# A change to a kernel

A Trainium2 kernel in raw Bass. Each change is traced through the code before it is run; then its result is given, and at the end why.

## The inputs

From the reference program:

~~~python
kernel_name = 'mk_xattn_seq_d1_seqx_r8_c16d22'
~~~

The reference program's inputs, by name, type and shape:

~~~text
x: float32 [128, 64, 128]
ctx_1024: float32 [128, 64, 128]
mask_BxS2_ff1: float32 [128, 64]
L0_xattn_w_q: float32 [128, 1024]
L0_xattn_w_k: float32 [128, 1024]
L0_xattn_w_v: float32 [128, 1024]
L0_xattn_w_r: float32 [128, 1024]
L0_xattn_mlp_w: float32 [1024, 128]
L0_xattn_u1: float32 [1, 16, 1, 64]
L0_xattn_u2: float32 [1, 16, 1, 64]
L0_xattn_R: float32 [128, 128]
L0_xattn_ln_gamma: float32 [128]
L0_xattn_ln_beta: float32 [128]
~~~

## The kernel

This version passes the check below. Parts that the changes do not touch are left out, as marked.

~~~python
from contextlib import ExitStack
import concourse.bass as bass
from concourse import mybir
def xattn_program(nc, x, h, mask, w_q, w_k, w_v, w_r, mlp_w, u1, u2, R, gamma, beta, out):
    F32, F32R = mybir.dt.float32, mybir.dt.float32r
    ALU = mybir.AluOpType
    ACT = mybir.ActivationFunctionType
    AX = mybir.AxisListType
    B, SEG, MODEL = x.shape
    TOT = h.shape[1]
    NH, D = u1.shape
    XR, HR = SEG // NH, TOT // NH
    NB = NH * D // D
    NC = NB // 2
    PAIRS = B // 2
    HP = PAIRS // 2
    GP = 4
    GROUPS = PAIRS // GP
    BANK = 512
    HALF = 64
    SHRINK = 2.0**-40
# ... lines 22 to 74 stand in the diff
        def sem(name):
            return ctx.enter_context(nc.semaphore(name))
        wq = sb("wq", [128, NC * 128])
        wqT = sb("wqT", [128, NC, MODEL])
        wk_hi, wk_lo = sb("wk_hi", [128, NC * 128], F32R), sb("wk_lo", [128, NC * 128], F32R)
        wv_hi, wv_lo = sb("wv_hi", [128, NC * 128], F32R), sb("wv_lo", [128, NC * 128], F32R)
        mlp = sb("mlp", [128, NC, MODEL])
# ... lines 82 to 85 left out
        gamma_b, beta_b = sb("gamma_b", [128, MODEL]), sb("beta_b", [128, MODEL])
        ident = sb("ident", [128, 128])
        u1s, u2T = sb("u1s", [128, NH]), sb("u2T", [128, NH])
        mask_i = sb("mask_i", [128, PAIRS])
# ... lines 90 to 92 left out
        x_res = sb("x_res", [128, XR * MODEL])
        xT = sb("xT", [128, XR * B])
        xT_hi, xT_lo = sb("xT_hi", [128, XR * B], F32R), sb("xT_lo", [128, XR * B], F32R)
        hT_hi, hT_lo = sb("hT_hi", [128, HR * B], F32R), sb("hT_lo", [128, HR * B], F32R)
# ... lines 97 to 100 left out
        pos_in = [sb(f"pos_in{k}", [128, GP * TOT]) for k in range(4)]
        val_in = [sb(f"val_in{k}", [128, 2, GP, D]) for k in range(4)]
        prob = [sb(f"prob{k}", [128, GP * TOT]) for k in range(4)]
        probT = [sb(f"probT{k}", [128, GP, 128]) for k in range(2)]
        least = sb("least", [128, 4, GP])
        shift = sb("shift", [128, 4, GP])
        total = sb("total", [128, 4, GP])
        inverse = sb("inverse", [128, 4, GP])
        weight = sb("weight", [128, 4, GP])
        attT = sb("attT", [128, NC, XR, B])
        y = sb("y", [128, XR * MODEL])
        stats, mean_var = sb("stats", [128, XR, 6]), sb("mean_var", [128, XR, 2])
        rstd = sb("rstd", [128, XR])
        psum = ctx.enter_context(nc.psum_tensor("psum", [128, 8, BANK], F32))
# ... lines 115 to 121 stand in the diff
        wk_raw, wv_raw, wr_raw = (kT[0][:, k * 1024:(k + 1) * 1024] for k in range(3))
        R_tok = kT[0][:, 3072:3200]
        u1_rows, u2_rows = kT[0][0:NH, 3200:3328], kT[0][0:NH, 3328:3456]
        mask_tok = kT[0][:, 3456:3520]
        wr_twice = kT[1][:, 0:2048]
        RT = kT[1][:, 2048:2176]
        u2r_row = kT[1][0:1, 0:NH * TOT]
        setup_loaded = sem("setup_loaded")
        gammas_loaded = sem("gammas_loaded")
        ident_zero, ident_ready = sem("ident_zero"), sem("ident_ready")
        pool_fills, dve_fills = sem("pool_fills"), sem("dve_fills")
        weights_high, weights_split = sem("weights_high"), sem("weights_split")
        setup_products, setup_copied = sem("setup_products"), sem("setup_copied")
        u2r_stored = sem("u2r_stored")
        x_loaded, h_loaded, u2r_loaded, res_loaded = sem("x_loaded"), sem("h_loaded"), sem("u2r_loaded"), sem("res_loaded")
        diag_ready, u1_ready = sem("diag_ready"), sem("u1_ready")
        job_done, job_act, job_dve = sem("job_done"), sem("job_act"), sem("job_dve")
        pos_stored, val_stored = [sem(f"pos_stored{k}") for k in range(4)], [sem(f"val_stored{k}") for k in range(4)]
        pos_loaded, val_loaded = [sem(f"pos_loaded{k}") for k in range(4)], [sem(f"val_loaded{k}") for k in range(4)]
        scores_done, scores_added, scores_marked = sem("scores_done"), sem("scores_added"), sem("scores_marked")
        least_done, shift_done, exp_done = sem("least_done"), sem("shift_done"), sem("exp_done")
        inverse_done, weight_done, prob_done = sem("inverse_done"), sem("weight_done"), sem("prob_done")
        transposed, probT_done, values_done = sem("transposed"), sem("probT_done"), sem("values_done")
        att_act, att_dve = sem("att_act"), sem("att_dve")
        stats_done, aggr_done = sem("stats_done"), sem("aggr_done")
        norm_steps, y_stored = sem("norm_steps"), sem("y_stored")
        NORM_STEPS = 6
        SETUP_LOADS = 11
        x_rows = x.rearrange("b s m -> b (s m)")
        h_rows = h.rearrange("b s m -> b (s m)")
        out_rows = out.rearrange("b s m -> b (s m)")
        def rows(array, n, width):
            return array[:, bass.ds(n * width, width)]
        def key_cols(g, half, c, e):
            view = kT[g][HALF * half:HALF * (half + 1), :].rearrange("k (p t c e) -> k p t c e", t=HR, c=NC, e=2)
# ... lines 157 to 161 left out
        def att_cols(g, half, f):
            b = HALF * half + GP * g
            return attT[HALF * f:HALF * (f + 1), :, :, b:b + GP].rearrange("k a s b -> k b s a")
        def att_from(half, f):
            view = att_bank[HALF * half:HALF * (half + 1), 0:GP * SEG].rearrange("k (b s a f) -> k b s a f", b=GP, s=XR, f=2)
            return view[:, :, :, :, f]
# ... lines 168 to 171 left out
        def _(sp):
# ... lines 173 to 175 left out
                (u1_rows[:, 0:D], u1), (u1_rows[:, D:2 * D], u1), (u2_rows[:, 0:D], u2), (u2_rows[:, D:2 * D], u2),
                (mask_tok, mask),
            ]
            for dst, src in loads:
# ... lines 180 to 186 stand in the diff
            def load_u2r(n):
                sp.dma_start(u2r[:, 0:TOT], u2r_dram[0:1, bass.ds(n * TOT, TOT)].partition_broadcast(128)).then_inc(u2r_loaded, 16)
            def store_jobs(n, slots, jobs):
                for at, _, kind, what in jobs:
                    if kind == "pos":
                        s, ag = what
                        k = s + XR * ag
                        sp.wait_ge(job_dve, dve_before(n) + count(slots, ON_DVE, at + 1))
                        dst = pos_dram[bass.ds(n + 1, 1), :, (16 * s + 4 * ag) * TOT:(16 * s + 4 * ag + 4) * TOT]
                        sp.dma_start(dst.rearrange("o b c -> (o b) c"), pos_out[k % 4][:, :]).then_inc(pos_stored[k % 4], 16)
                    if kind == "val":
                        t, vh = what
                        k = 2 * t + vh
                        sp.wait_ge(job_act, act_before(n) + count(slots, ON_ACT, at + 1))
# ... lines 201 to 215 stand in the diff
            load_tokens(0)
            sp.wait_ge(setup_copied, 3)
# ... lines 218 to 259 stand in the diff
                                    pattern=[[-1, 128]], channel_multiplier=1).then_inc(ident_ready, 1)
            nc.gpsimd.memset(r_diag[:, :], 0.0).then_inc(pool_fills, 1)
# ... lines 262 to 265 left out
            def fill_diag(n):
                nc.gpsimd.tensor_copy(r_diag[0:HALF, 0:TOT], rT[0:HALF, bass.ds(n * TOT, TOT)])
                nc.gpsimd.tensor_copy(r_diag[HALF:, TOT:], rT[HALF:, bass.ds(n * TOT, TOT)]).then_inc(diag_ready, 1)
                pool.wait_ge(diag_ready, n + 1)
            def fill_u1(n):
                nc.gpsimd.tensor_copy(u1_head[:, :], u1s[:, bass.ds(n, 1)]).then_inc(u1_ready, 1)
            pool.wait_ge(setup_copied, 2)
# ... lines 273 to 289 stand in the diff
                    if k < NORM_STEPS:
                        pool.wait_ge(norm_steps, n * NORM_STEPS + k)
                pool.wait_ge(aggr_done, n + 1)
                step(1, nc.gpsimd.tensor_tensor(rstd[:, :], mean_var[:, :, 1], epsilon[:, :], ALU.add))
                step(2, nc.gpsimd.tensor_tensor(rstd[:, :], rstd[:, :], power[:, :], ALU.pow))
                step(3, nc.gpsimd.tensor_tensor(y3, y3, mean_var[:, :, 0].unsqueeze(2).to_broadcast([128, XR, MODEL]), ALU.subtract))
                step(4, nc.gpsimd.tensor_tensor(y3, y3, rstd[:, :].unsqueeze(2).to_broadcast([128, XR, MODEL]), ALU.mult))
# ... lines 297 to 305 stand in the diff
            for k in range(2):
                nc.scalar.activation(wqT[:, 4 * k:4 * k + 4, :], psum[:, k, :].rearrange("k (c m) -> k c m", c=4), ACT.Copy)
            nc.scalar.activation(RT, psum[:, 2, 0:128], ACT.Copy)
            nc.scalar.activation(u1s[:, :], psum[:, 2, 128:144], ACT.Copy, scale=SHRINK)
            nc.scalar.activation(u2T[:, :], psum[:, 2, 144:160], ACT.Copy)
            for half in range(2):
# ... lines 312 to 323 left out
            def copy_jobs(n, slots, jobs):
                for at, bank, kind, what in jobs:
                    if kind not in ON_ACT:
                        continue
                    ps = job_bank[bank]
                    act.wait_ge(job_done, jobs_before(n) + (at + 1))
                    if kind == "tokens" and what == 0:
                        nc.scalar.activation(xT[:, :], ps, ACT.Copy)
                        last = nc.scalar.activation(xT_hi[:, :], ps, ACT.Copy)
                    if kind == "tokens" and what > 0:
                        last = nc.scalar.activation(hT_hi[:, (what - 1) * BANK:what * BANK], ps, ACT.Copy)
                    if kind == "fold":
                        last = nc.scalar.activation(fold_hi[:, what * BANK:(what + 1) * BANK], ps, ACT.Copy, scale=SHRINK)
                    if kind == "val":
                        k = 2 * what[0] + what[1]
                        if not isinstance(n, int) or n >= 0 or k >= 4:
                            act.wait_ge(val_stored[k % 4], (n + 1) * 64 + 16 * (k // 4))
                        last = nc.scalar.activation(val_out[k % 4][:, :], ps, ACT.Copy)
                    if kind == "key":
                        g, c = what
                        src = ps.rearrange("k (t z p) -> k t z p", t=HR, z=2)
                        for half in range(2):
                            last = nc.scalar.activation(key_cols(g, half, c, 0), src[0:HALF, :, half, :], ACT.Copy)
                    if kind == "query":
# ... lines 348 to 390 stand in the diff
            nc.vector.memset(fold_lo[:, NB * TOT:].bitcast(F32), 0.0).then_inc(dve_fills, 1)
            nc.vector.memset(u2r[:, TOT:], -1.0).then_inc(dve_fills, 1)
            dve.wait_ge(setup_loaded, 16 * SETUP_LOADS)
            nc.vector.tensor_copy(wr_twice.rearrange("m (b z d) -> m b z d", z=2, d=D),
                                  wr_raw.rearrange("m (b d) -> m b d", d=D).unsqueeze(2).to_broadcast([128, NB, 2, D])).then_inc(weights_high, 1)
            nc.vector.tensor_copy(wk_hi[:, :], wk_raw).then_inc(weights_high, 1)
            nc.vector.tensor_copy(wv_hi[:, :], wv_raw).then_inc(weights_high, 1)
            dve.wait_ge(weights_high, 3)
            nc.vector.tensor_tensor(wk_lo[:, :], wk_raw, wk_hi[:, :].bitcast(F32), ALU.subtract)
# ... lines 400 to 406 stand in the diff
                    if kind in ("tokens", "fold"):
                        dve.wait_ge(job_act, act_before(n) + count(slots, ON_ACT, at + 1))
                    if kind == "tokens" and what == 0:
                        last = nc.vector.tensor_tensor(xT_lo[:, :], ps, xT_hi[:, :].bitcast(F32), ALU.subtract)
                    if kind == "tokens" and what > 0:
                        part = slice((what - 1) * BANK, what * BANK)
# ... lines 413 to 417 left out
                    if kind == "pos":
# ... lines 419 to 422 left out
                        if not isinstance(n, int) or n >= 0 or k >= 4:
                            dve.wait_ge(pos_stored[k % 4], (n + 1) * 64 + 16 * (k // 4))
                        last = nc.vector.tensor_tensor(pos_out[k % 4][:, :].rearrange("b (a j) -> b a j", j=TOT),
                                                       ps.rearrange("b (a j) -> b a j", j=TOT),
                                                       window(u2r, WIN, SEG - 1 - 16 * s - 4 * ag, -1), ALU.add)
                    if kind == "key":
                        g, c = what
                        src = ps.rearrange("k (t z p) -> k t z p", t=HR, z=2)
                        for half in range(2):
# ... lines 432 to 486 stand in the diff
                last_stats.then_inc(stats_done, 1)
                dve.wait_ge(dve_fills, 3)
                dve.wait_ge(stats_done, n + 1)
# ... lines 490 to 498 stand in the diff
                nc.tensor.matmul(dst, lhs[0], rhs[0], start=True, stop=False)
# ... lines 500 to 508 left out
            nc.tensor.transpose(psum[0:SEG, 2, 160:288], mask_tok, ident[:, :]).then_inc(setup_products, 1)
# ... lines 510 to 516 left out
            for n in range(NH):
                last = nc.tensor.matmul(psum[0:1, n // 4, 128 * (n % 4):128 * (n % 4 + 1)], u2T[0:D, n:n + 1],
                                        rT[0:D, n * TOT:(n + 1) * TOT], start=True, stop=True)
# ... lines 520 to 522 left out
            pe.wait_ge(dve_fills, 3)
# ... lines 524 to 537 stand in the diff
                        pe.wait_ge(job_dve, dve_before(n) + count(slots, ON_DVE, end))
                    if kind == "tokens":
                        src = x_tok if what == 0 else h_tok
                        pe.wait_ge(x_loaded if what == 0 else h_loaded, (n + 1) * 16 + 16)
                        first = 0 if what == 0 else 4 * (what - 1)
# ... lines 543 to 550 left out
                    if kind == "pos":
                        s, ag = what
                        if what == (0, 0):
                            copied(FOLD[-1])
                        start = 4 * ag * TOT + SEG - 1 - 16 * s - 4 * ag
                        last = product(ps.rearrange("b (a j) -> b a j", j=TOT),
                                       [part[:, s * B:(s + 1) * B] for part in x_parts],
                                       [window(part, NB * TOT + SEG, start, TOT - 1) for part in (fold_hi, fold_lo)])
                    if kind == "val":
                        t, vh = what
                        last = product(ps, [part[:, t * B:(t + 1) * B] for part in h_parts],
                                       [part[:, vh * BANK:(vh + 1) * BANK] for part in (wv_hi, wv_lo)])
                    if kind == "key":
                        g, c = what
                        last = product(ps.rearrange("k (t z p) -> k t z p", t=HR, z=2),
                                       [part[:, c * 128:(c + 1) * 128] for part in (wk_hi, wk_lo)],
                                       [part[:, :].rearrange("m (t z p) -> m t z p", t=HR, z=2)[:, :, :, HP * g:HP * (g + 1)]
                                        for part in h_parts])
                    if kind == "query":
# ... lines 570 to 575 left out
                    if kind == "out":
                        pe.wait_ge(att_act, n * GROUPS + GROUPS)
                        pe.wait_ge(att_dve, n * GROUPS + GROUPS)
                        for s in range(XR):
                            for c in range(NC):
# ... lines 581 to 633 stand in the diff
    import numpy as np
# ... lines 635 to 644 left out
    for name, a in zip(_NAMES, given):
        a = np.ascontiguousarray(a)
        arrays[f"in_{name}"] = a
        args.append(nc.dram_tensor(f"in_{name}", a.shape, mybir.dt.from_np(a.dtype), kind="ExternalInput").ap())
    args.append(nc.dram_tensor("out", x.shape, mybir.dt.from_np(x.dtype), kind="ExternalOutput").ap())
    xattn_program(nc, *args)
    result = run_bass_kernel_spmd(nc, [arrays], core_ids=[0])
    return result.results[0]["out"]
~~~

## The check

Each version is built for the chip and then run in the instruction-level simulator with its race detector on. The run must end, and the outputs must be finite and agree with the reference within bounds. A version can fail by a data race, a semaphore race, a deadlock, NaN or inf, wrong values, a read of memory that it has not written, or a refusal by the build. The simulator fills memory that was never written with NaN and refuses most reads of bytes that still belong to an earlier tile. The race detector takes semaphore waits and drains, with what follows from them, as order. Queue order serves between TensorE's matmuls and transposes, except in the row-tile case below; on another engine it does not order a compute instruction's write after an earlier compute instruction's read, whatever the distance. It also counts as data races, when nothing orders them, two engines on one PSUM bank and 32-partition quadrant, reads included; two matmuls from different row tiles of one tiling mode into one bank and quadrant; and two Pool instructions in which different Q7 cores both read or both write the same 16 partitions, the cores being counted from each operand's start partition. A wait on an engine's compute instruction covers its earlier compute instructions. Most reads of SBUF or PSUM bytes last written under another tensor's name are refused, padding included.

## Change 1, to the kernel above

~~~diff
--- before.py
+++ after.py
@@ -22,53 +22,74 @@
     EXP_SCALE = -(1.0 / SHRINK) / D**0.5
     EPS = 1e-5
     WIN = TOT + SEG
-    TOKENS = [("tokens", k) for k in range(3)]
+    LAG_T, LAG_V = 3, 4
+    FIRST = 6
+    OUT_SLOT = GROUPS + LAG_V
+    NORM_SLOT = OUT_SLOT + 1
+    TOKENS = [("tokens", k) for k in (1, 2, 0)]
     FOLD = [("fold", k) for k in range(4)]
-    POSVAL = []
-    for k in range(16):
-        POSVAL += [("pos", (k % XR, k // XR)), ("val", (k // 2, k % 2))]
+    POS = [("pos", (k % XR, k // XR)) for k in range(16)]
+    VAL = [("val", (k // 2, k % 2)) for k in range(16)]
     KEYS = [[("key", (g, c)) for c in range(NC)] + [("query", (g, c)) for c in range(NC // 2)] for g in range(2)]
-    NEXT = TOKENS + FOLD + POSVAL + KEYS[0]
     OUT = [("out", 0)]
-    PROLOGUE = [NEXT]
-    LAG_T, LAG_V = 2, 3
-    SLOTS = GROUPS + LAG_V
-    def spread(last):
-        slots = [[] for _ in range(SLOTS)]
-        for k, job in enumerate(KEYS[1]):
-            slots[k // 2].append(job)
-        if not last:
-            slots[6] += TOKENS[:2]
-            slots[7] += TOKENS[2:] + FOLD[:3]
-            rest = FOLD[3:] + POSVAL + KEYS[0]
-            for k, job in enumerate(rest):
-                slots[8 + k * (SLOTS - 8) // len(rest)].append(job)
-        slots[-1] += OUT
+    POSVAL = sum(([p, v] for p, v in zip(POS, VAL[4:])), []) + POS[12:]
+    BLOCK_START = TOKENS + VAL[:3] + FOLD[:2] + VAL[3:4] + FOLD[2:]
+    LOAD_SLOT = GROUPS - 2
+    def spread(slots, jobs, over):
+        for k, job in enumerate(jobs):
+            slots[over[k * len(over) // len(jobs)]].append(job)
+    def block_slots(n):
+        first = 13 if n == -1 else FIRST
+        slots = {i: [] for i in range(first, FIRST + GROUPS)}
+        if n == -1:
+            slots[13] += BLOCK_START + POSVAL + KEYS[0]
+        elif n is None:
+            spread(slots, BLOCK_START, range(FIRST, FIRST + 2))
+            spread(slots, POSVAL, range(FIRST + 2, LOAD_SLOT))
+            spread(slots, KEYS[0], range(LOAD_SLOT, GROUPS))
+        if n != NH - 1:
+            spread(slots, KEYS[1], range(GROUPS, OUT_SLOT))
+        if n != -1:
+            slots[OUT_SLOT] += OUT
         return slots
-    BODY, LAST = spread(False), spread(True)
+    PROLOGUE, BODY, LAST = block_slots(-1), block_slots(None), block_slots(NH - 1)
     ON_ACT = ("tokens", "fold", "val", "key", "query")
     ON_DVE = ("tokens", "fold", "pos", "key", "query", "out")
+    def known(n):
+        return isinstance(n, int)
+    def stage(n, i, lag):
+        g = i - lag
+        if g < GROUPS:
+            return None if known(n) and n < 0 else (n, g)
+        return None if known(n) and n == NH - 1 else (n + 1, g - GROUPS)
+    def wait_some(engine, semaphore, count):
+        if not known(count) or count > 0:
+            engine.wait_ge(semaphore, count)
     def count(slots, kinds, end=None):
-        return sum(k in kinds for k, _ in sum(slots, [])[:end])
+        return sum(k in kinds for k, _ in sum(slots.values(), [])[:end])
     ALL = ON_ACT + ON_DVE
     PRO_JOBS, BODY_JOBS = count(PROLOGUE, ALL), count(BODY, ALL)
     PRO_ACT, BODY_ACT = count(PROLOGUE, ON_ACT), count(BODY, ON_ACT)
     PRO_DVE, BODY_DVE = count(PROLOGUE, ON_DVE), count(BODY, ON_DVE)
-    RINGS = 4
-    assert BODY_JOBS % RINGS == 0
-    PRO_BANK = -PRO_JOBS % RINGS
+    RING = 4
+    assert BODY_JOBS % RING == 0
+    PRO_BANK = -PRO_JOBS % RING
     def jobs_before(n):
-        return 0 if isinstance(n, int) and n < 0 else n * BODY_JOBS + PRO_JOBS
+        return 0 if known(n) and n < 0 else n * BODY_JOBS + PRO_JOBS
     def act_before(n):
-        return 0 if isinstance(n, int) and n < 0 else n * BODY_ACT + PRO_ACT
+        return 0 if known(n) and n < 0 else n * BODY_ACT + PRO_ACT
     def dve_before(n):
-        return 0 if isinstance(n, int) and n < 0 else n * BODY_DVE + PRO_DVE
+        return 0 if known(n) and n < 0 else n * BODY_DVE + PRO_DVE
     def numbered(slots, first_bank=0):
-        at, result = 0, []
-        for jobs in slots:
-            result.append([(at + k, (first_bank + at + k) % RINGS, *job) for k, job in enumerate(jobs)])
+        at, result = 0, {}
+        for i, jobs in slots.items():
+            result[i] = [(at + k, (first_bank + at + k) % RING, *job) for k, job in enumerate(jobs)]
             at += len(jobs)
         return result
+    def block_of(n):
+        return {-1: PROLOGUE, NH - 1: LAST}[n] if known(n) else BODY
+    def numbered_block(n):
+        return numbered(block_of(n), PRO_BANK if known(n) and n < 0 else 0).items()
     with ExitStack() as ctx:
         def sb(name, shape, dt=F32):
             return ctx.enter_context(nc.sbuf_tensor(name, shape, dt))
@@ -115,7 +136,7 @@
         score_bank = [psum[:, k, :] for k in range(2)]
         prob_bank = psum[:, 2, :]
         att_bank = psum[:, 3, :]
-        job_bank = [psum[:, 4 + k, :] for k in range(RINGS)]
+        job_bank = [psum[:, 4 + k, :] for k in range(RING)]
         pos_dram = nc.dram_tensor("pos_dram", (NH, B, SEG * TOT), F32, kind="Internal").ap()
         val_dram = nc.dram_tensor("val_dram", (NH, B, TOT * D), F32, kind="Internal").ap()
         u2r_dram = nc.dram_tensor("u2r_dram", (1, NH * TOT), F32, kind="Internal").ap()
@@ -180,7 +201,6 @@
                 sp.dma_start(dst, src).then_inc(setup_loaded, 16)
             sp.dma_start(gamma_b[:, :], gamma.partition_broadcast(128)).then_inc(gammas_loaded, 16)
             sp.dma_start(beta_b[:, :], beta.partition_broadcast(128)).then_inc(gammas_loaded, 16)
-            sp.sem_inc(y_stored, 16)
             def load_tokens(n):
                 sp.dma_start(x_tok[:, :], rows(x_rows, n, XR * MODEL)).then_inc(x_loaded, 16)
                 sp.dma_start(h_tok[:, :], rows(h_rows, n, HR * MODEL)).then_inc(h_loaded, 16)
@@ -201,15 +221,15 @@
                         dst = val_dram[bass.ds(n + 1, 1), :, k * BANK:(k + 1) * BANK]
                         sp.dma_start(dst.rearrange("o b c -> (o b) c"), val_out[k % 4][:, :]).then_inc(val_stored[k % 4], 16)
             def load_pos(n, g):
+                wait_some(sp, scores_added, n * GROUPS + (g - 3))
                 for half in range(2):
                     b = HALF * half + GP * g
                     src = pos_dram[bass.ds(n, 1), b:b + GP, :].rearrange("o p (i j) -> (o i) p j", j=TOT)
                     dst = pos_in[g % 4][HALF * half:HALF * (half + 1), :].rearrange("i (p j) -> i p j", j=TOT)
                     sp.dma_start(dst, src).then_inc(pos_loaded[g % 4], 16)
             def load_val(n, g):
+                wait_some(sp, values_done, n * GROUPS + (g - 3))
                 for half in range(2):
-                    if half == 1 and g == GROUPS - 1:
-                        sp.wait_ge(scores_added, n * GROUPS + g)
                     b = HALF * half + GP * g
                     src = val_dram[bass.ds(n, 1), b:b + GP, :].rearrange("o p (j d) -> (o j) p d", d=D)
                     sp.dma_start(val_in[g % 4][:, half, :, :], src).then_inc(val_loaded[g % 4], 16)
@@ -218,42 +238,32 @@
             sp.dma_start(u2r_dram, u2r_row).then_inc(u2r_stored, 16)
             sp.wait_ge(u2r_stored, 16)
             load_u2r(0)
-            store_jobs(-1, PROLOGUE, numbered(PROLOGUE, PRO_BANK)[0])
-            for k in range(4):
-                sp.wait_ge(pos_stored[k], 64)
-            for g in range(3):
-                load_pos(0, g)
-            def head(n, last):
-                if not last:
-                    load_tokens(n + 1)
-                    load_u2r(n + 1)
-                sp.dma_start(x_res[:, :], rows(x_rows, n, XR * MODEL)).then_inc(res_loaded, 16)
-                for k in range(4):
-                    sp.wait_ge(val_stored[k], n * 64 + 64)
-                slots = LAST if last else BODY
-                for slot, jobs in enumerate(numbered(slots)):
-                    if slot + 3 < GROUPS:
-                        if slot >= 1:
-                            sp.wait_ge(scores_added, n * GROUPS + slot)
-                        load_pos(n, slot + 3)
-                    if slot < GROUPS:
-                        if slot >= 4:
-                            sp.wait_ge(values_done, n * GROUPS + (slot - 3))
-                        load_val(n, slot)
+            def block_program(n):
+                slots = block_of(n)
+                for i, jobs in numbered_block(n):
+                    if i == FIRST and slots is not LAST:
+                        load_tokens(n + 1)
+                        load_u2r(n + 1)
+                    if i == FIRST + 4:
+                        sp.dma_start(x_res[:, :], rows(x_rows, n, XR * MODEL)).then_inc(res_loaded, 16)
+                    if i == LOAD_SLOT and slots is not LAST:
+                        for k in range(4):
+                            sp.wait_ge(pos_stored[k], (n + 1) * 64 + 64)
+                    if stage(n, i, -2):
+                        load_pos(*stage(n, i, -2))
+                    if i == GROUPS + 1 and slots is not LAST:
+                        for k in range(4):
+                            sp.wait_ge(val_stored[k], (n + 1) * 64 + 64)
+                    if stage(n, i, 1):
+                        load_val(*stage(n, i, 1))
                     store_jobs(n, slots, jobs)
-                if not last:
-                    for k in range(4):
-                        sp.wait_ge(pos_stored[k], n * 64 + 128)
-                    for g in range(3):
-                        load_pos(n + 1, g)
-                sp.wait_ge(norm_steps, n * NORM_STEPS + NORM_STEPS)
-                sp.dma_start(rows(out_rows, n, XR * MODEL), y[:, :]).then_inc(y_stored, 16)
+            block_program(-1)
             with sp.Fori(0, NH - 1) as n:
-                head(n, False)
-            head(NH - 1, True)
-            sp.wait_ge(y_stored, 16 * (NH + 1))
+                block_program(n)
+            block_program(NH - 1)
         @block.gpsimd
         def _(pool):
+            pool.sem_inc(y_stored, 16)
             nc.gpsimd.memset(ident[:, :], 0.0).then_inc(ident_zero, 1)
             pool.wait_ge(ident_zero, 1)
             nc.gpsimd.affine_select(out=ident[:, :], in_=ident[:, :], compare_op=ALU.not_equal, fill=1.0, base=0,
@@ -273,17 +283,12 @@
             pool.wait_ge(pool_fills, 5)
             fill_diag(0)
             fill_u1(0)
-            def head(n, last):
-                for g in range(GROUPS):
-                    if g == 4 and not last:
-                        pool.wait_ge(prob_done, n * GROUPS + g)
-                        fill_diag(n + 1)
-                    if g == 10 and not last:
-                        fill_u1(n + 1)
-                    pool.wait_ge(weight_done, n * GROUPS + (g + 1))
-                    p = prob[g % 4][:, :].rearrange("k (p j) -> k p j", j=TOT)
-                    nc.gpsimd.tensor_tensor(p, p, weight[:, g % 4, :].unsqueeze(2).to_broadcast([128, GP, TOT]),
-                                            ALU.mult).then_inc(prob_done, 1)
+            def probabilities(n, g):
+                pool.wait_ge(weight_done, n * GROUPS + (g + 1))
+                p = prob[g % 4][:, :].rearrange("k (p j) -> k p j", j=TOT)
+                nc.gpsimd.tensor_tensor(p, p, weight[:, g % 4, :].unsqueeze(2).to_broadcast([128, GP, TOT]),
+                                        ALU.mult).then_inc(prob_done, 1)
+            def layer_norm(n):
                 y3 = y[:, :].rearrange("b (s m) -> b s m", m=MODEL)
                 def step(k, instruction):
                     instruction.then_inc(norm_steps, 1)
@@ -297,9 +302,25 @@
                 pool.wait_ge(gammas_loaded, 32)
                 step(5, nc.gpsimd.tensor_tensor(y3, y3, gamma_b[:, :].unsqueeze(1).to_broadcast([128, XR, MODEL]), ALU.mult))
                 step(6, nc.gpsimd.tensor_tensor(y3, y3, beta_b[:, :].unsqueeze(1).to_broadcast([128, XR, MODEL]), ALU.add))
+                pool.wait_ge(norm_steps, n * NORM_STEPS + NORM_STEPS)
+                nc.gpsimd.dma_start(rows(out_rows, n, XR * MODEL), y[:, :]).then_inc(y_stored, 16)
+            def block_program(n):
+                slots = block_of(n)
+                for i in slots:
+                    if i == FIRST and slots is not LAST:
+                        pool.wait_ge(prob_done, n * GROUPS + (FIRST - 1))
+                        fill_diag(n + 1)
+                    if i == FIRST + 4 and slots is not LAST:
+                        fill_u1(n + 1)
+                    if stage(n, i, 1):
+                        probabilities(*stage(n, i, 1))
+                    if i == NORM_SLOT and slots is not PROLOGUE:
+                        layer_norm(n)
+            block_program(-1)
             with pool.Fori(0, NH - 1) as n:
-                head(n, False)
-            head(NH - 1, True)
+                block_program(n)
+            block_program(NH - 1)
+            pool.wait_ge(y_stored, 16 * (NH + 1))
         @block.scalar
         def _(act):
             act.wait_ge(setup_products, 1)
@@ -348,43 +369,42 @@
                         g, cc = what
                         if isinstance(n, int) and n < 0:
                             act.wait_ge(pool_fills, 5)
-                        act.wait_ge(u1_ready, n + (2 - g))
+                        act.wait_ge(u1_ready, n + 2)
                         src = ps.rearrange("k (q s z p) -> k q s z p", q=2, s=XR, z=2)
                         for half in range(2):
                             last = nc.scalar.activation(query_cols(g, half, cc, 0), src[0:HALF, :, :, half, :], ACT.Identity,
                                                         bias=u1_head[0:HALF, :], scale=SHRINK)
                     last.then_inc(job_act, 1)
-            copy_jobs(-1, PROLOGUE, numbered(PROLOGUE, PRO_BANK)[0])
-            def head(n, last):
-                slots = LAST if last else BODY
-                for slot, jobs in enumerate(numbered(slots)):
-                    g = slot - LAG_T
-                    if 0 <= g < GROUPS:
-                        act.wait_ge(transposed, n * GROUPS + (g + 1))
-                        if g >= 2:
-                            act.wait_ge(values_done, n * GROUPS + (g - 1))
+            def block_program(n):
+                slots = block_of(n)
+                for i, jobs in numbered_block(n):
+                    if stage(n, i, LAG_T):
+                        m, g = stage(n, i, LAG_T)
+                        act.wait_ge(transposed, m * GROUPS + (g + 1))
+                        wait_some(act, values_done, m * GROUPS + (g - 1))
                         nc.scalar.activation(probT[g % 2][:, :, :], prob_bank.rearrange("j (p i) -> j p i", p=GP),
                                              ACT.Copy).then_inc(probT_done, 1)
-                    g = slot - LAG_V
-                    if g >= 0:
-                        act.wait_ge(values_done, n * GROUPS + (g + 1))
-                        if g == 0:
-                            act.wait_ge(job_done, jobs_before(n))
+                    if stage(n, i, LAG_V):
+                        m, g = stage(n, i, LAG_V)
+                        act.wait_ge(values_done, m * GROUPS + (g + 1))
+                        if i == OUT_SLOT and slots is not PROLOGUE:
+                            act.wait_ge(job_done, jobs_before(n) + count(slots, ALL))
                         for f in range(2):
                             last_copy = nc.scalar.activation(att_cols(g, 0, f), att_from(0, f), ACT.Copy)
                         last_copy.then_inc(att_act, 1)
                     copy_jobs(n, slots, jobs)
-                    g = slot
-                    if g < GROUPS:
-                        act.wait_ge(shift_done, n * GROUPS + (g + 1))
+                    if stage(n, i, 0):
+                        m, g = stage(n, i, 0)
+                        act.wait_ge(shift_done, m * GROUPS + (g + 1))
                         for p in range(GP):
                             e = prob[g % 4][:, p * TOT:(p + 1) * TOT]
                             last_exp = nc.scalar.activation(e, e, ACT.Exp, bias=shift[:, g % 4, p:p + 1], scale=EXP_SCALE,
                                                             accum_out=total[:, g % 4, p:p + 1])
                         last_exp.then_inc(exp_done, 1)
+            block_program(-1)
             with act.Fori(0, NH - 1) as n:
-                head(n, False)
-            head(NH - 1, True)
+                block_program(n)
+            block_program(NH - 1)
         @block.vector
         def _(dve):
             nc.vector.memset(fold_hi[:, NB * TOT:].bitcast(F32), 0.0).then_inc(dve_fills, 1)
@@ -400,7 +420,7 @@
             nc.vector.tensor_tensor(wv_lo[:, :], wv_raw, wv_hi[:, :].bitcast(F32), ALU.subtract).then_inc(weights_split, 1)
             def copy_jobs(n, slots, jobs):
                 for at, bank, kind, what in jobs:
-                    if kind not in ON_DVE:
+                    if kind not in ON_DVE or kind == "out":
                         continue
                     ps = job_bank[bank]
                     dve.wait_ge(job_done, jobs_before(n) + (at + 1))
@@ -432,55 +452,20 @@
                             last = nc.vector.tensor_copy(key_cols(g, half, c, 1), src[HALF:, :, half, :])
                     if kind == "query":
                         g, cc = what
-                        dve.wait_ge(u1_ready, n + (2 - g))
+                        dve.wait_ge(u1_ready, n + 2)
                         if isinstance(n, int) and n < 0:
                             dve.wait_ge(pool_fills, 5)
                         src = ps.rearrange("k (q s z p) -> k q s z p", q=2, s=XR, z=2)
                         for half in range(2):
                             last = nc.vector.tensor_scalar(query_cols(g, half, cc, 1), src[HALF:, :, :, half, :], SHRINK,
                                                            u1_head[HALF:, :], ALU.mult, ALU.add)
-                    if kind == "out":
-                        dve.wait_ge(res_loaded, n * 16 + 16)
-                        dve.wait_ge(y_stored, n * 16 + 16)
-                        last = nc.vector.tensor_tensor(y[:, :], ps, x_res[:, :], ALU.add)
                     last.then_inc(job_dve, 1)
-            copy_jobs(-1, PROLOGUE, numbered(PROLOGUE, PRO_BANK)[0])
-            def row_weights(n, g):
-                dve.wait_ge(exp_done, n * GROUPS + (g + 1))
-                nc.vector.reciprocal(inverse[:, g % 4, :], total[:, g % 4, :]).then_inc(inverse_done, 1)
-                dve.wait_ge(inverse_done, n * GROUPS + (g + 1))
-                nc.vector.tensor_tensor(weight[:, g % 4, :], inverse[:, g % 4, :], mask_i[:, GP * g:GP * (g + 1)],
-                                        ALU.mult).then_inc(weight_done, 1)
-            def head(n, last):
-                slots = LAST if last else BODY
-                for slot, jobs in enumerate(numbered(slots)):
-                    g = slot
-                    if g < GROUPS:
-                        s = prob[g % 4][:, :]
-                        s3 = s.rearrange("k (p j) -> k p j", j=TOT)
-                        dve.wait_ge(scores_done, n * GROUPS + (g + 1))
-                        dve.wait_ge(pos_loaded[g % 4], n * 128 + 32 * (g // 4 + 1))
-                        if g >= 4:
-                            dve.wait_ge(transposed, n * GROUPS + (g - 3))
-                        nc.vector.tensor_tensor(s, score_bank[g % 2], pos_in[g % 4][:, :], ALU.add).then_inc(scores_added, 1)
-                        dve.wait_ge(scores_added, n * GROUPS + (g + 1))
-                        nc.vector.scalar_tensor_tensor(out=s, in0=s, scalar=0.0, in1=s, op0=ALU.is_equal,
-                                                       op1=ALU.subtract).then_inc(scores_marked, 1)
-                        dve.wait_ge(scores_marked, n * GROUPS + (g + 1))
-                        nc.vector.tensor_reduce(least[:, g % 4, :], s3, AX.X, ALU.min).then_inc(least_done, 1)
-                        dve.wait_ge(least_done, n * GROUPS + (g + 1))
-                        nc.vector.tensor_scalar(shift[:, g % 4, :], least[:, g % 4, :], -EXP_SCALE, None, ALU.mult).then_inc(shift_done, 1)
-                    if 1 <= slot <= GROUPS:
-                        row_weights(n, slot - 1)
-                    g = slot - LAG_V
-                    if g >= 0:
-                        dve.wait_ge(values_done, n * GROUPS + (g + 1))
-                        if g == 0:
-                            dve.wait_ge(job_done, jobs_before(n))
-                        for f in range(2):
-                            last_copy = nc.vector.tensor_copy(att_cols(g, 1, f), att_from(1, f))
-                        last_copy.then_inc(att_dve, 1)
-                    copy_jobs(n, slots, jobs)
+            def output(n, slots):
+                (_, bank, _, _), = numbered(slots)[OUT_SLOT]
+                dve.wait_ge(job_done, jobs_before(n) + count(slots, ALL))
+                dve.wait_ge(res_loaded, n * 16 + 16)
+                dve.wait_ge(y_stored, n * 16 + 16)
+                nc.vector.tensor_tensor(y[:, :], job_bank[bank], x_res[:, :], ALU.add).then_inc(job_dve, 1)
                 dve.wait_ge(job_dve, dve_before(n) + count(slots, ON_DVE))
                 for s in range(XR):
                     last_stats = nc.vector.bn_stats(stats[:, s, :], y[:, s * MODEL:(s + 1) * MODEL])
@@ -490,9 +475,48 @@
                 for s in range(XR):
                     last_aggr = nc.vector.bn_aggr(mean_var[:, s, :], stats[:, s, :])
                 last_aggr.then_inc(aggr_done, 1)
+            def scores(n, g):
+                s = prob[g % 4][:, :]
+                s3 = s.rearrange("k (p j) -> k p j", j=TOT)
+                dve.wait_ge(scores_done, n * GROUPS + (g + 1))
+                dve.wait_ge(pos_loaded[g % 4], n * 128 + 32 * (g // 4 + 1))
+                wait_some(dve, transposed, n * GROUPS + (g - 3))
+                nc.vector.tensor_tensor(s, score_bank[g % 2], pos_in[g % 4][:, :], ALU.add).then_inc(scores_added, 1)
+                dve.wait_ge(scores_added, n * GROUPS + (g + 1))
+                nc.vector.scalar_tensor_tensor(out=s, in0=s, scalar=0.0, in1=s, op0=ALU.is_equal,
+                                               op1=ALU.subtract).then_inc(scores_marked, 1)
+                dve.wait_ge(scores_marked, n * GROUPS + (g + 1))
+                nc.vector.tensor_reduce(least[:, g % 4, :], s3, AX.X, ALU.min).then_inc(least_done, 1)
+                dve.wait_ge(least_done, n * GROUPS + (g + 1))
+                nc.vector.tensor_scalar(shift[:, g % 4, :], least[:, g % 4, :], -EXP_SCALE, None, ALU.mult).then_inc(shift_done, 1)
+            def row_weights(n, g):
+                dve.wait_ge(exp_done, n * GROUPS + (g + 1))
+                nc.vector.reciprocal(inverse[:, g % 4, :], total[:, g % 4, :]).then_inc(inverse_done, 1)
+                dve.wait_ge(inverse_done, n * GROUPS + (g + 1))
+                nc.vector.tensor_tensor(weight[:, g % 4, :], inverse[:, g % 4, :], mask_i[:, GP * g:GP * (g + 1)],
+                                        ALU.mult).then_inc(weight_done, 1)
+            def block_program(n):
+                slots = block_of(n)
+                for i, jobs in numbered_block(n):
+                    if stage(n, i, 0):
+                        scores(*stage(n, i, 0))
+                    if stage(n, i, 1):
+                        row_weights(*stage(n, i, 1))
+                    if stage(n, i, LAG_V):
+                        m, g = stage(n, i, LAG_V)
+                        dve.wait_ge(values_done, m * GROUPS + (g + 1))
+                        if i == OUT_SLOT and slots is not PROLOGUE:
+                            dve.wait_ge(job_done, jobs_before(n) + count(slots, ALL))
+                        for f in range(2):
+                            last_copy = nc.vector.tensor_copy(att_cols(g, 1, f), att_from(1, f))
+                        last_copy.then_inc(att_dve, 1)
+                    copy_jobs(n, slots, jobs)
+                    if i == NORM_SLOT and slots is not PROLOGUE:
+                        output(n, slots)
+            block_program(-1)
             with dve.Fori(0, NH - 1) as n:
-                head(n, False)
-            head(NH - 1, True)
+                block_program(n)
+            block_program(NH - 1)
         @block.tensor
         def _(pe):
             def product(dst, lhs, rhs):
@@ -524,14 +548,14 @@
             x_parts = xT_hi, xT_lo
             h_parts = hT_hi, hT_lo
             def do_jobs(n, slots, jobs):
-                order = sum(slots, [])
+                order = sum(slots.values(), [])
                 for at, bank, kind, what in jobs:
                     ps = job_bank[bank]
-                    if at >= RINGS:
-                        pe.wait_ge(job_act, act_before(n) + count(slots, ON_ACT, at - RINGS + 1)) \
-                            if count(slots, ON_ACT, at - RINGS + 1) else None
-                        pe.wait_ge(job_dve, dve_before(n) + count(slots, ON_DVE, at - RINGS + 1)) \
-                            if count(slots, ON_DVE, at - RINGS + 1) else None
+                    if at >= RING:
+                        pe.wait_ge(job_act, act_before(n) + count(slots, ON_ACT, at - RING + 1)) \
+                            if count(slots, ON_ACT, at - RING + 1) else None
+                        pe.wait_ge(job_dve, dve_before(n) + count(slots, ON_DVE, at - RING + 1)) \
+                            if count(slots, ON_DVE, at - RING + 1) else None
                     def copied(job):
                         end = order.index(job) + 1
                         pe.wait_ge(job_act, act_before(n) + count(slots, ON_ACT, end))
@@ -581,53 +605,54 @@
                                 last = nc.tensor.matmul(ps[:, MODEL * s:MODEL * (s + 1)], attT[:, c, s, :], mlp[:, c, :],
                                                         start=(c == 0), stop=(c == NC - 1))
                     last.then_inc(job_done, 1)
-            do_jobs(-1, PROLOGUE, numbered(PROLOGUE, PRO_BANK)[0])
-            def head(n, last):
-                slots = LAST if last else BODY
-                pe.wait_ge(job_act, act_before(n))
-                pe.wait_ge(job_dve, dve_before(n))
-                for slot, jobs in enumerate(numbered(slots)):
-                    g = slot
-                    if g < GROUPS:
+            def block_program(n):
+                slots = block_of(n)
+                for i, jobs in numbered_block(n):
+                    if stage(n, i, 0):
+                        m, g = stage(n, i, 0)
                         half = g * GP // HP
-                        if g * GP == HP:
-                            end = sum(slots, []).index(KEYS[1][-1]) + 1
+                        if i == GROUPS:
+                            end = sum(slots.values(), []).index(KEYS[0][-1]) + 1
                             pe.wait_ge(job_act, act_before(n) + count(slots, ON_ACT, end))
                             pe.wait_ge(job_dve, dve_before(n) + count(slots, ON_DVE, end))
-                        if g >= 2:
-                            pe.wait_ge(scores_added, n * GROUPS + (g - 1))
+                        wait_some(pe, scores_added, m * GROUPS + (g - 1))
                         for k in range(GP):
                             p = GP * g - HP * half + k
                             last_mm = nc.tensor.matmul(score_bank[g % 2][:, k * TOT:(k + 1) * TOT],
                                                        q_diag[half][:, 128 * p:128 * (p + 1)],
                                                        kT[half][:, TOT * p:TOT * (p + 1)], start=True, stop=True)
                         last_mm.then_inc(scores_done, 1)
-                    g = slot - LAG_T
-                    if 0 <= g < GROUPS:
-                        pe.wait_ge(prob_done, n * GROUPS + (g + 1))
-                        if g >= 1:
-                            pe.wait_ge(probT_done, n * GROUPS + g)
+                    if stage(n, i, LAG_T):
+                        m, g = stage(n, i, LAG_T)
+                        pe.wait_ge(prob_done, m * GROUPS + (g + 1))
+                        wait_some(pe, probT_done, m * GROUPS + g)
                         for k in range(GP):
                             last_mm = nc.tensor.transpose(prob_bank[:, 128 * k:128 * (k + 1)], prob[g % 4][:, TOT * k:TOT * (k + 1)],
                                                           ident[:, :])
                         last_mm.then_inc(transposed, 1)
-                    g = slot - LAG_V
-                    if g >= 0:
-                        pe.wait_ge(probT_done, n * GROUPS + (g + 1))
-                        pe.wait_ge(val_loaded[g % 4], n * 128 + 32 * (g // 4 + 1))
-                        if g >= 1:
-                            pe.wait_ge(att_act, n * GROUPS + g)
-                            pe.wait_ge(att_dve, n * GROUPS + g)
+                    if i == OUT_SLOT and slots is not PROLOGUE:
+                        do_jobs(n, slots, jobs)
+                    if stage(n, i, LAG_V):
+                        m, g = stage(n, i, LAG_V)
+                        pe.wait_ge(probT_done, m * GROUPS + (g + 1))
+                        pe.wait_ge(val_loaded[g % 4], m * 128 + 32 * (g // 4 + 1))
+                        wait_some(pe, att_act, m * GROUPS + g)
+                        wait_some(pe, att_dve, m * GROUPS + g)
                         for k in range(GP):
                             for z in range(2):
                                 last_mm = nc.tensor.matmul(att_bank[HALF * z:HALF * (z + 1), SEG * k:SEG * (k + 1)],
                                                            val_in[g % 4][:, z, k, :], probT[g % 2][:, k, SEG * z:SEG * (z + 1)],
                                                            start=True, stop=True)
                         last_mm.then_inc(values_done, 1)
-                    do_jobs(n, slots, jobs)
+                    if i == FIRST:
+                        pe.wait_ge(job_act, act_before(n))
+                        pe.wait_ge(job_dve, dve_before(n))
+                    if i != OUT_SLOT:
+                        do_jobs(n, slots, jobs)
+            block_program(-1)
             with pe.Fori(0, NH - 1) as n:
-                head(n, False)
-            head(NH - 1, True)
+                block_program(n)
+            block_program(NH - 1)
 _NAMES = ["x", "h", "mask", "w_q", "w_k", "w_v", "w_r", "mlp_w", "u1", "u2", "R", "gamma", "beta"]
 def kernel(x, ctx_1024, mask_BxS2_ff1, L0_xattn_w_q, L0_xattn_w_k, L0_xattn_w_v, L0_xattn_w_r, L0_xattn_mlp_w,
            L0_xattn_u1, L0_xattn_u2, L0_xattn_R, L0_xattn_ln_gamma, L0_xattn_ln_beta):
~~~

### Trace

1. The hunks in order.
- Header: LAG_T, LAG_V become 3, 4. FIRST = 6, OUT_SLOT = 20, NORM_SLOT = 21. TOKENS is reordered to 1, 2, 0; `BLOCK_START` places `VAL[:3]` before the folds; slots become dictionaries; RINGS is renamed RING.
- `job_bank`: the rename only.
- SP: `sem_inc(y_stored)` and the output store leave; `load_pos`/`load_val` gain waits; `block_program` replaces `head`.
- Pool: `probabilities`, `layer_norm`, the output DMA, and the `y_stored` increments and final wait.
- ACT: `u1_ready` waits, probT, attT and exp by `stage`.
- DVE: "out" leaves `copy_jobs` for `output`; `scores` becomes a function.
- PE: the order of `do_jobs`, the block-start wait moved to FIRST, scores, transposes and values by `stage`.

2. Sizes. `mask_tok` is 64 columns wide and u1s takes 16 PSUM columns, so SEG = 64 and NH = 16. The 128-column windows and the full partition range give TOT = MODEL = B = 128 and D = 64. Then XR = 4, HR = 8, NC = 8, PAIRS = 64, GROUPS = 16. Jobs: BLOCK_START 3+3+2+1+2 = 11, POSVAL 24+4 = 28, KEYS 12 each, OUT 1. BODY has 64 (divisible by 4), PROLOGUE 63, LAST 1. PRO_BANK = -63 % 4 = 1, so the prologue ends on bank 3 and the body starts on bank 0. The ring arithmetic closes.

3. Stages. A body block walks slots 6..21. At lag 0 slot 6 gives (n, 6), slot 15 gives (n, 15), slot 16 gives (n+1, 0), slot 21 gives (n+1, 5). The prologue walks 13..21: scores (0, 0..5), transposes (0, 0..2), values (0, 0) and (0, 1). The last block has no n+1 stage. Every group is visited once per lag: the prologue leaves off at lag 4 with group 1, and body slot 6 at lag 4 is group 2. This closes.

4. SP loads. `load_pos(n, g)` at slot g-2 waits `scores_added` to n*16+g-3, which means group g-4 has been added, freeing `pos_in[g % 4]`. Slot 14 waits `pos_stored[k]` to (n+1)*64+64; all pos jobs sit in slots 8..13 (prologue 13), whose stores were issued before. Slot 17 does the same for `val_stored`. No wait needs a store issued later on SP. `load_val` at slot g+1 needs values of group g-4, done by PE at slot g. No cycle appears.

5. Could the `x_res` load at slot 10 overwrite data `output(n-1)` still reads? At slot 9 SP waits `scores_added` ≥ n*16+8, that is scores (n, 7), which DVE issues after `output(n-1)` at slot 21 of the earlier block. A wait on an engine's compute instruction covers its earlier compute instructions, so this closes.

6. `u1_head`: queries of both KEYS lists of head n+1 wait `u1_ready` ≥ n+2. `fill_u1(n+1)` runs at slot 10 after probabilities (n, 8), whose `weight_done` chain passes ACT's exp (n, 8) and DVE's weights, both later than the preceding block's query copies. Closed. `y_stored` starts at 16 through Pool's increment, each output adds 16, and `output(n)` waits n*16+16. Closed.

7. Job order on PE in BLOCK_START, prologue or body: at=0 tokens 1, at=1 tokens 2, at=2 tokens 0, at=3 val (0, 0), at=4 val (0, 1), at=5 val (1, 0), at=6 fold 0. In a body block `spread` puts k*2//11 = 0 for k = 0..5, so the first six run back to back in slot 6.

8. What does val (0, 0) read? `product(ps, [part[:, t * B:(t + 1) * B] for part in h_parts], ...)` with t = 0 reads `hT_hi` and `hT_lo` columns 0..127. `hT_hi[:, (what - 1) * BANK:what * BANK]` with what = 1 is columns 0..511, written by ACT in the copy of job at=0; the low part is DVE's subtraction for the same job. The question is which PE wait stands between them.

9. Waits at at=3. `if at >= RING:` is 3 >= 4, false, so no ring wait. The "val" branch contains only `t, vh = what` and the product; it calls no `copied`. The "pos" branch has `if what == (0, 0): copied(FOLD[-1])`, but pos (0, 0) now stands at at=11. The ring wait of val (0, 1) at at=4 does ask `job_act` and `job_dve` for one further count, yet it follows val (0, 0) in the PE stream.

10. Could an earlier wait cover it? At slot 6 `pe.wait_ge(job_act, act_before(n))` covers only jobs before this block. Token jobs wait `x_loaded` and `h_loaded`, which order DMAs, not the token copies. The tail of the token branch and the fold branch (543 to 550) are left out; the fold branch would run only at at=6, after this read, and a token-branch wait on its own block's copies is not printed. ACT's copy waits on `job_done`, which orders ACT after PE's transposes, the opposite direction from what is needed.

11. Before the change val (0, 0) followed pos (0, 0) in POSVAL, so the `copied(FOLD[-1])` wait covered all three token copies on both engines. The reorder took val 0 out from under that wait. Nor does queue order help: the Trainium skill's architecture page states that the engines run in parallel and synchronize only through semaphores, so ACT's and DVE's writes are unordered with PE's read.

12. Consequence. In the prologue the matmul may see `hT` before its first write (NaN); in bodies it may see the previous head's tokens. Whatever the timing, the write of `hT_hi`/`hT_lo` columns 0..127 and PE's read have no semaphore path between them. In the prologue no earlier job exists that could supply one.

13. Remaining vals. val (0, 1) at at=4 waits one ACT and one DVE copy, which is tokens 1; val (1, 0) waits two; val (1, 1) at at=8 waits five jobs. t = 0 and 1 lie in tokens 1, so these close. Later pos and val follow `copied(FOLD[-1])`. OUT in BODY is at=63 and waits `att_act`/`att_dve` to (n+1)*16. DVE's `output` reads bank 3 after `job_done` for the whole block, and PE's next block waits `job_dve` at slot 6 before new jobs. These close.

14. Weighing. No deadlock, no build refusal and no count fault was found. One fault stands: val (0, 0), third after the tokens 1 transposes, reads `hT` without waiting for either copy. A race detector that works from semaphore order would report it on every schedule; an unwritten read is possible only if the matmul really gets ahead. The forecast is a data race on `hT_hi`/`hT_lo`. The residual doubt is the left-out token lines.

Verdict before the run: it fails with a data race (chance of passing: 10 in 100).

### Result

The version failed with a data race.

~~~text
RaceCondition: Single-core race (core 0)
WRITE(hT_hi) without proper synchronization with prior op READ(hT_hi) which is PE instruction #58, but this WRITE is only synchronized with PE instructions through #48.
Prior Instruction I-2943 :  PE Matmult out=[dt.float32@psum_set+2048:[[4096, 128], [1, 512]]] in=[dt.float32r@wv_lo_set:[[1024, 128], [1, 512]], dt.float32r@hT_hi_set:[[1024, 128], [1, 128]]] start_tensor_calc=False stop_tensor_calc=False tile_size=(128, 128) tile_position=(0, 0) 
Current Instruction I-978 : ACT Activation wait:S[job_done]>=1 out=[dt.float32r@hT_hi_set:[[1024, 128], [1, 512]]] in=[dt.float32@psum_set+2560:[[4096, 128], [1, 512]], 0, 1, 0] func=ActivationFunctionType.Copy  update:S[job_act]++1
~~~

## Trying a fix

Steps 8 to 12 found this fault. I-2943, PE #58, is prologue val (0, 0): `psum_set+2048`, job bank 0. ACT's I-978 is the tokens 1 copy from `psum_set+2560`, ordered only through PE #48. The read needs both engines' tokens 1 copies first.

~~~diff
--- before.py
+++ after.py
@@ -583,4 +583,6 @@
                     if kind == "val":
                         t, vh = what
+                        if what == (0, 0):
+                            copied(TOKENS[0])
                         last = product(ps, [part[:, t * B:(t + 1) * B] for part in h_parts],
                                        [part[:, vh * BANK:(vh + 1) * BANK] for part in (wv_hi, wv_lo)])
~~~

`copied(TOKENS[0])` waits for one ACT and one DVE copy beyond the block's start, so `hT_hi` and `hT_lo` columns 0..127 are written before the product. The counts equal the ring wait of val (0, 1) one job later, and the tokens 1 copies do not depend on val (0, 0), so no new deadlock arises. Later vals are covered by ring waits or `copied(FOLD[-1])`. The remaining risk is a second fault hidden behind this early one. Chance of passing: 85 in 100.

The patched version stopped with an error in the simulator.

~~~text
RuntimeError: Attempt to update semaphore #153 y_stored in software dma but it must start at 0 and instead its value is 16
~~~

### A second try, on top of the first

The data race on `hT_hi` no longer shows, so the first patch served; it let the run reach a fault behind it. The message says a software DMA updates `y_stored`, #153, which must start at 0 but holds 16. Change 1 moved the output store from SP to `nc.gpsimd.dma_start(...)`, and the Trainium skill's DMA page says Pool's DMAs are software-generated and a DMA semaphore must be 0 at first use. `pool.sem_inc(y_stored, 16)` supplies that 16, so layer_norm(0)'s store is refused; step 6 checked only the counts. The repair drops the head start and takes 16 from both waits on it: `output(n)` needs n stores, n * 16, and Pool's last wait needs 16 * NH. The store stays on Pool, as the change intended.

~~~diff
--- before.py
+++ after.py
@@ -264,5 +264,4 @@
         @block.gpsimd
         def _(pool):
-            pool.sem_inc(y_stored, 16)
             nc.gpsimd.memset(ident[:, :], 0.0).then_inc(ident_zero, 1)
             pool.wait_ge(ident_zero, 1)
@@ -321,5 +320,5 @@
                 block_program(n)
             block_program(NH - 1)
-            pool.wait_ge(y_stored, 16 * (NH + 1))
+            pool.wait_ge(y_stored, 16 * NH)
         @block.scalar
         def _(act):
@@ -465,5 +464,5 @@
                 dve.wait_ge(job_done, jobs_before(n) + count(slots, ALL))
                 dve.wait_ge(res_loaded, n * 16 + 16)
-                dve.wait_ge(y_stored, n * 16 + 16)
+                dve.wait_ge(y_stored, n * 16)
                 nc.vector.tensor_tensor(y[:, :], job_bank[bank], x_res[:, :], ALU.add).then_inc(job_dve, 1)
                 dve.wait_ge(job_dve, dve_before(n) + count(slots, ON_DVE))
~~~

The semaphore now starts at 0 and only the 16 output stores raise it. `output(0)` waits for 0 and passes; `output(n)` waits for n stores, so `y` is overwritten only after store n-1 has read it. Store n follows that wait through `aggr_done` and `norm_steps`, so its increment is ordered. No other printed line uses `y_stored`. The run had already reached the first store; a fault that appears only in later blocks remains possible. Chance of passing: 85 in 100.

The patched version passed the check.

The run confirms that no race is left on `hT_hi` or `hT_lo` and that Pool's store is accepted once `y_stored` starts at 0; the patched version was not run on a chip. Both patches cure. The first gives up the overlap of val (0, 0) with the tokens 1 copies; the second gives up nothing, since `output(0)` needs no earlier store. The second edit's three lines were run together with the first, none alone.

## Why change 1 failed

For the race, the deciding rule comes from the Trainium skill's architecture page: engines run in parallel and synchronize only through semaphores. Before the change, `copied(FOLD[-1])` at pos (0, 0) stood ahead of val (0, 0) in the PE stream. On a chip nothing orders the two in the failing version either, and a read that comes first would get unwritten or old data (not run).

The second fault falls under the rule used in the second try, as the message words it: a semaphore that a software DMA updates must be 0 at its first DMA use. Before the change SP raised `y_stored` by 16 and stored `y` itself, so no software DMA updated it; the simulator's message words its refusal for a software DMA, and the move to Pool brought that refusal to bear.

The trace in hindsight. Steps 8 to 10 decided the race: job 3 is below RING, the "val" branch lacks `copied`, and the first ring wait follows the read. Recounted, BLOCK_START 11, POSVAL 28, BODY 64 and pos (0, 0) at 11 hold.

The first result settles step 12's doubt for `hT_hi`: the simulator made the read before the write. It also settles step 10's doubt that a left-out token line might wait: none protects this pair. The `hT_lo` half in step 8 rests on partly left-out DVE lines, and no message names it.

Step 6 closed `y_stored` on its counts, which hold, but did not weigh the start value that Pool's store needs. Step 14 therefore counted one fault where the runs showed two, the second hidden until the first was mended; the patched version has neither.

To carry over. When jobs are reordered in a ring, check every consumer that moved ahead of the job carrying the explicit wait; the first RING jobs of a block get no ring wait, so one of them that reads copies made in the same block needs a wait on those copies, its own or one earlier in the PE stream. When a DMA moves to Pool, check also that its semaphore is 0 at its first use there.
